# A change to a kernel

A Trainium2 kernel in Tile. Each change is traced through the code before it is run; then its result is given, and at the end why.

## The inputs

The reference program's inputs, by name, type and shape:

~~~text
L0_attn_hidden_states: float32 [16, 512, 128]
L0_attn_w_attn: float32 [384, 128]
L0_attn_b_attn: float32 [384]
L0_attn_w_proj: float32 [128, 128]
L0_attn_b_proj: float32 [128]
L0_ffn_Wg: float32 [128, 8]
L0_ffn_bg: float32 [8]
L0_ffn_W1: float32 [8, 128, 512]
L0_ffn_b1: float32 [8, 512]
L0_ffn_W2: float32 [8, 512, 128]
L0_ffn_b2: float32 [8, 128]
L1_attn_w_Q: float32 [128, 128]
L1_attn_w_K: float32 [128, 128]
L1_attn_w_V: float32 [128, 128]
L1_ffn_w_gate: float32 [352, 128]
L1_ffn_w_up: float32 [352, 128]
L1_ffn_w_down: float32 [128, 352]
~~~

## The kernel

This version passes the check below. Parts that the changes do not touch are left out, as marked.

~~~python
import math
from contextlib import ExitStack
import concourse.bass as bass
import concourse.tile as tile
from concourse import mybir
from concourse._compat import with_exitstack
F32 = mybir.dt.float32
BF16 = mybir.dt.bfloat16
I32 = mybir.dt.int32
F32R = mybir.dt.float32r
AF = mybir.ActivationFunctionType
ALU = mybir.AluOpType
AX = mybir.AxisListType
PSUM = bass.MemoryType.PSUM
P = 128
H = 16
D = 8
NI = 4
NS = 4
BLOCK = 16
EPS = 1e-5
MASKED = -float(2**30)
C_ID, C_MQ, C_MK, C_HM, C_ONE, C_REV, C_END = 0, 128, 256, 384, 388, 392, 400
# ... lines 24 to 49 left out
):
    nc = tc.nc
    B, S, E = x_in.shape
    NC = S // P
    NE, _, DFF = w1.shape
    NF = DFF // P
    TS = 512
    CAP = B * S + TS
    NT = 2 * B * S // TS + NE - 1
    ROW = E + 3
    I = w_gate.shape[0]
    SCALE = float(D) ** -0.5
    cp = ctx.enter_context(tc.tile_pool(name="const", bufs=1))
    cst = cp.tile([P, C_END], F32, name="cst")
    nc.sync.dma_start(out=cst, in_=consts)
    ident = cst[:, C_ID : C_ID + P]
    xs = []
    for b in range(B):
        xb = cp.tile([P, NC, E], F32, name=f"x{b}")
# ... lines 69 to 74 left out
    bv_sb = cp.tile([E, 1], F32, name="bv_sb")
# ... lines 76 to 93 left out
    ident_bf = cp.tile([P, P], BF16, name="ident_bf")
    nc.vector.tensor_copy(ident_bf, ident)
    mask_bf = cp.tile([P, 2, P], BF16, name="mask_bf")
    nc.vector.tensor_copy(
        mask_bf, cst[:, C_MQ : C_MQ + P].unsqueeze(1).to_broadcast([P, 2, P])
    )
    magic_bias = cp.tile([P, 1], F32, name="magic_bias")
    nc.gpsimd.memset(magic_bias, -1.5 * 2.0**22)
    mhalf = cp.tile([P, NC], F32, name="mhalf")
    nc.gpsimd.memset(mhalf, -0.5)
    ones = cp.tile([1, P], F32, name="ones")
    nc.gpsimd.memset(ones, 1.0)
    route = ctx.enter_context(tc.tile_pool(name="route", bufs=1, space=bass.MemoryType.DRAM))
    REST = CAP - TS
    x_rows = route.tile([NE * CAP + CAP, ROW], F32, name="x_rows")
    y_rows = route.tile([NT * TS, E], F32, name="y_rows")
    slots = cp.tile([P, B, 2, NC], I32, name="slots")
    backs = cp.tile([P, B, 2, NC], I32, name="backs")
    tri = cp.tile([P, 2, P], BF16, name="tri")
    nc.vector.tensor_scalar(tri[:, 0, :], cst[:, C_MQ : C_MQ + P], 0.0, None, ALU.is_lt)
    nc.vector.memset(tri[:, 1, :], 1.0)
    rev = cst[:, C_REV : C_REV + NE].unsqueeze(1)
    first = cp.tile([P, NE], F32, name="first")
    nc.vector.tensor_scalar(
        first, cst[:, C_REV : C_REV + NE], -float(CAP), float(NE * CAP), ALU.mult, ALU.add
    )
    free = cp.tile([P, NE], F32, name="free")
    nc.vector.tensor_copy(free, first)
    last = {}
    def in_order(ins, queue="pe", passing=False):
        if queue in last:
            tc.add_manual_dep(
                ins.ins, last[queue].name,
                mybir.DependencyInfo(
                    mybir.DependencyClass.NoSync, mybir.DependencyReason.DATA
                ),
                reason="in_order",
            )
# ... lines 132 to 137 stand in the diff
        mv = pool.tile([P, NC, 2], F32, tag="ln_mv", name="ln_mv")
        for c in range(NC):
            ins = nc.vector.bn_stats(st[:, c, :], xb[:, c, :])
            if turns:
                in_order(ins, queue="dve")
        for c in range(NC):
            nc.vector.bn_aggr(mv[:, c, :], st[:, c, :])
        ve = pool.tile([P, NC], F32, tag="ln_ve", name="ln_ve")
        nc.vector.tensor_scalar(ve, mv[:, :, 1], EPS, None, ALU.add)
        rstd = pool.tile([P, NC], F32, tag="ln_rstd", name="ln_rstd")
        in_order(nc.gpsimd.tensor_tensor(rstd, ve, mhalf, ALU.pow), queue="pool")
        nm = pool.tile([P, NC], F32, tag="ln_nm", name="ln_nm")
        nc.vector.tensor_scalar(nm, mv[:, :, 0], -1.0, None, ALU.mult)
        if xn is None:
            xn = pool.tile([P, NC, E], F32, tag="xn", name="xn")
        if by_act:
            nc.vector.tensor_tensor(nm, nm, rstd, ALU.mult)
            for c in range(NC):
                nc.scalar.activation(
                    xn[:, c, 0:E], xb[:, c, :], AF.Identity,
                    bias=nm[:, c : c + 1], scale=rstd[:, c : c + 1],
                )
            return xn
        for c in range(NC):
            ins = (by or nc.gpsimd).tensor_scalar(
                xn[:, c, 0:E],
                xb[:, c, :],
                nm[:, c : c + 1],
                rstd[:, c : c + 1],
                ALU.add,
                ALU.mult,
            )
            if by is None:
                in_order(ins, queue="pool")
        return xn
    def mm(out, lhsT, rhs, start=True, stop=True):
        return in_order(nc.tensor.matmul(out, lhsT, rhs, start=start, stop=stop))
# ... lines 175 to 177 left out
        ps = psum("ps_t")
# ... lines 179 to 183 left out
    def table(name, shape, dtype=F32):
        return cp.tile(shape, dtype, name=name)
    steps = table("steps", [P, 1, NT], I32)
    nc.gpsimd.iota(steps, pattern=[[0, 1], [1, NT]], base=0, channel_multiplier=0)
    stepf = table("stepf", [P, 1, NT])
    nc.vector.tensor_copy(stepf, steps)
    NK = B * S // TS
    marks = table("marks", [P, 1, NK])
    nc.vector.tensor_scalar(marks, stepf[:, :, 0:NK], float(TS), None, ALU.mult)
    held = table("held", [P, NE, 1])
    over = table("over", [P, NE, NK + 1])
    nc.vector.memset(over, 0.0)
    owned = table("owned", [P, NE, 1])
    level = table("level", [P, NK, 1])
    ends = table("ends", [P, 2, NK])
    kth = table("kth", [P, NT, 1])
    spot = table("spot", [P, NT, 1])
    who = table("who", [P, NT, 1])
    code = table("code", [P, NT])
    row = table("row", [P, NT])
    plan = table("plan", [1, 2, NT], I32)
    ends_at = table("ends_at", [1, NE], I32)
    zeros = table("zeros", [P, 1, ROW])
    nc.vector.memset(zeros, 0.0)
    def rows_of(t, at):
        return t[at, :].rearrange("(k p) e -> p k e", p=P)
# ... lines 210 to 267 stand in the diff
            ins = nc.sync.dma_start(
                out=rows_of(x_rows, bass.ds(at, n)), in_=zeros.to_broadcast([P, n // P, ROW])
# ... lines 270 to 275 stand in the diff
        def small(tag, n=NE, dtype=F32):
            t = pool.tile([P, 2 * NC, n], dtype, tag=tag, name=tag, bufs=1)
            return t[:, 0:M, :]
# ... lines 279 to 288 stand in the diff
            xnT = st["xnT"]
            if u == 0:
                st["lg"] = small("g_lg")
# ... lines 292 to 364 stand in the diff
                out_offset=bass.IndirectOffsetOnAxis(
                    ap=slots[:, b0 + u, k, c : c + 1], axis=0
                ),
                in_=st[u][:, c, :],
                in_offset=None,
            ), queue="pool", passing=True)
            tc.declare_no_dep(ins.ins, group="sent", reason="other rows")
# ... lines 372 to 381 stand in the diff
        pool = front
        keep = actx.enter_context(tc.tile_pool(name=f"keep{layer}", bufs=1))
        dram = actx.enter_context(
            tc.tile_pool(name=f"dram{layer}", bufs=2, space=bass.MemoryType.DRAM)
        )
        ps_s = actx.enter_context(tc.tile_pool(name=f"ps_s{layer}", bufs=2, space=PSUM))
        ring = {}
        def own_ring():
            ps_c = actx.enter_context(tc.tile_pool(name=f"ps_c{layer}", bufs=4, space=PSUM))
            ring["act"] = lambda name: ps_c.tile([P, S], F32, tag="c", name=name)
        if causal:
            own_ring()
        NP = 8
        NHF = 4
        NQK = 4
        def for_dve(name):
            return ps_s.tile([P, 2, S], F32, tag="s", name=name)
# ... lines 399 to 409 stand in the diff
                nc.sync.dma_start(
                    out=bp[64 * j : 64 * (j + 1), :],
# ... lines 412 to 426 stand in the diff
        )
# ... lines 428 to 487 stand in the diff
                st[t] = parts
            def spread(hf):
                n = (2 * b + hf) % NQK
                cols = slice(NHF * hf, NHF * (hf + 1))
                for dst, parts, order in ((qs[n], st[0], (0, 0, 1, 1)), (ks[n], st[1], (0, 1, 0, 1))):
                    for c in range(4):
                        nc.sync.dma_start(
                            out=dst[c::D].bitcast(F32), in_=parts[order[c]][:, cols, :]
                        )
                nc.sync.dma_start(out=qs[n][SM::SM_STEP].bitcast(F32), in_=zrow.rearrange("l o c p -> l o (c p)").to_broadcast([4, NHF, S]))
                mx = front.tile([P, NC, 2, NHF], F32, tag="mx", name="mx", bufs=3)
                halves[b, hf] = dict(q=qs[n], k=ks[n], mx=mx)
            def values():
                ps = for_act("ps_v")
                for c in range(NC):
                    cols = slice(c * P, (c + 1) * P)
                    mm(ps[:, cols], st["xnT"][:, cols], w_sb[:, 2 * E : 3 * E])
                va = vas[b % NV]
                nc.scalar.copy(
                    va.rearrange("p c h d -> p (c h) d")[:, :, 0:D],
# ... lines 508 to 513 stand in the diff
        def strip(j):
            return slice(64 * j, 64 * (j + 1))
        def row_max(b, g, c, pairs):
            hv = halves[b, g // 2]
            n = (c + 1) * P if causal else S
            ps = for_dve("ps_max")
            p0 = 2 * (g % 2) + pairs[0]
            m = len(pairs)
            for u in range(m):
                for j in range(2):
                    r = strip(j)
                    mm(
                        ps[:, j, u * n : (u + 1) * n],
                        hv["q"][r, p0 + u, c * P : (c + 1) * P], hv["k"][r, p0 + u, 0:n],
                        start=u == 0, stop=not causal,
                    )
            s4 = ps[:, :, 0 : m * n].rearrange("p j (u n) -> p j u n", u=m)
# ... lines 531 to 546 stand in the diff
            for c in range(NC):
                turn_to(ps[0:R, c * P : (c + 1) * P], flat[:, c, :])
            mT = front.tile([R, S], F32R, tag="mT", name="mT")
            nc.scalar.copy(mT, ps[0:R, :])
            for p in range(NHF):
                nc.sync.dma_start(
                    out=hv["q"][SM::SM_STEP, p, :].bitcast(F32), in_=mT[p::NHF, :].bitcast(F32)
                )
        def main_parts(b, g):
            hv = halves[b, g // 2]
            va = state[b]["va"]
            pts = {}
            acc = {}
            def score(kc, pairs):
                q0 = kc * P if causal else 0
# ... lines 562 to 572 left out
                for j, ps in enumerate(tiles):
                    pt = pool.tile([P, S], F32, tag="pt", name="pt", bufs=12)
                    nc.scalar.activation(pt[:, 0 : m * n], ps[:, 0 : m * n], AF.Exp, scale=SCALE)
                    if causal:
                        head = pt[:, 0 : m * n].rearrange("p (u n) -> p u n", u=m)[:, :, 0:P]
                        in_order(
                            nc.gpsimd.affine_select(
                                head, head, pattern=[[0, m], [1, P]], base=0,
                                channel_multiplier=-1, compare_op=ALU.is_ge, fill=0.0,
                            ),
                            queue="pool",
# ... lines 584 to 586 left out
            def attend(kc):
# ... lines 588 to 591 left out
                for i in range(2):
                    for j in range(2):
                        s = 2 * j + i
                        mm(
                            av[32 * s : 32 * (s + 1), q0:S],
                            va[:, kc, NP * j + 2 * g + i, :],
                            pts.pop((kc, i, j)),
                            start=kc == 0, stop=kc == NC - 1,
                        )
            def leave():
                t = pool.tile([P, S], F32, tag="av_sb", name="av_sb")
                nc.scalar.copy(t, acc.pop(0))
                return t
            return score, attend, leave
        def divide(b, g, t):
            st = state[b]
            if g == 0:
                st["at"] = pool.tile([P, NC, E], F32, tag="at", name="at")
            ps = for_dve("ps_d")[:, 0, :]
            for c in range(NC):
                cols = slice(c * P, (c + 1) * P)
# ... lines 613 to 621 stand in the diff
                ALU.mult,
            )
        def turn_back(b):
            if causal:
                state[b]["aT"] = transposed(pool, for_act, state[b]["at"], "aT", nc.scalar.copy)
        def finish(b):
            at = state[b]["at"]
            xf = xs[b].rearrange("p c e -> p (c e)")
            if causal:
                aT = state[b]["aT"]
                ps = for_dve("ps_o")[:, 0, :]
# ... lines 633 to 639 stand in the diff
                ), queue="pool")
            del state[b]
        LEAD = 3
        G = 4
        groups = [(b, g) for b in range(B) for g in range(G)]
        def parts(blocks):
            return [(0, 1)] if causal and 2 * blocks * P <= S else [(0,), (1,)]
        def max_steps(n):
            if n >= len(groups):
                return []
            b, g = groups[n]
            return [
                [(lambda c=c, u=u: row_max(b, g, c, u)) for u in parts(c + 1)]
                for c in reversed(range(NC))
# ... lines 654 to 676 stand in the diff
            hooks = {}
            def between(i, part, f):
                def run(misc):
                    ring["act"] = misc
                    f()
                hooks.setdefault((i, part), []).append(run)
            def start(b, i):
                norm, turn, q, k, first, values, second = prologue(b)
                between(i, 2, lambda: collect(front, b))
                between(i + 3, 0, norm)
                for m, f in enumerate((turn, q, k, first)):
                    between(i + 4 + m // 2, 2 * (m % 2), f)
# ... lines 689 to 694 stand in the diff
            rows = [f for n in range(LEAD) for fs in max_steps(n) for f in fs]
            for m, f in enumerate(rows):
                between(NE + 6 + m // 3, m % 3, f)
            m = 2 * len(rows) // 3
            between(NE + 6 + m // 3, m % 3, lambda: max_done(1))
            values, second = start(1, 2 * NE - 1)
            moe(hooks)
            pool = actx.enter_context(tc.tile_pool(name="scores", bufs=2))
            keep = actx.enter_context(tc.tile_pool(name="keep", bufs=1))
            own_ring()
            value_columns(1)
            strips(3)
            value_columns(2)
            ahead[1], ahead[2] = values, second
        behind, left = [], []
        gate = {}
        def gate_after(b, step):
            ng = 2 if b < B - 2 else 1
# ... lines 713 to 743 stand in the diff
                if now in ahead:
                    ahead.pop(now)()
                if kc == 2 and left:
                    bb, gg, t = left.pop(0)
                    divide(bb, gg, t)
                    if gg == G - 1:
                        later.setdefault(now + 1, []).append(lambda bb=bb: turn_back(bb))
                        later.setdefault(now + 2, []).append(lambda bb=bb: finish(bb))
                        if causal:
                            gate_after(bb, now + 2)
                for f in later.pop(now, []):
# ... lines 755 to 760 stand in the diff
            behind.append(lambda b=b, g=g, f=leave: left.append((b, g, f())))
            max_done(nxt, NC * (n + 1))
        while behind:
            behind.pop(0)()
        for bb, gg, t in left:
            divide(bb, gg, t)
            if gg == G - 1:
                turn_back(bb)
                finish(bb)
                if causal:
                    gate_after(bb, NC * len(groups))
# ... lines 772 to 777 stand in the diff
        nb = n // BLOCK
        width = width or n
        def blocks(t):
            return t.rearrange("p (n k) -> p n k", k=BLOCK)
        def tmp(tag):
            t = pool.tile([P, width], F32, tag=f"{tag}{width}", name=f"{tag}{n}", bufs=bufs)
            return t[0:parts, 0:n]
        def small(tag):
            t = pool.tile([P, nb, 1], F32, tag=f"{tag}{n}", name=f"{tag}{n}")
            return t[0:parts]
        mx = small("q_mx")
        nc.vector.tensor_reduce(mx, blocks(src), AX.X, ALU.max, apply_absolute_value=True)
        sc = small("q_sc")
        nc.vector.tensor_scalar(sc, mx, 1.0 / 6.0, 1e-12, ALU.mult, ALU.max)
# ... lines 792 to 794 left out
        wide = [parts, nb, BLOCK]
# ... lines 796 to 803 left out
        nc.scalar.activation(r, m, AF.Relu, bias=magic_bias[0:parts], scale=2.0**22)
# ... lines 805 to 808 left out
    def places_back(pool, b):
        NB = NK + 1
# ... lines 811 to 832 left out
        wide = [P, 2 * NC, NE * NB]
# ... lines 834 to 842 left out
        at = pool.tile(few, F32, tag="pb_at", name="pb_at", bufs=1)
# ... lines 844 to 847 left out
    def collect(pool, b):
        for k in range(2):
            got = pool.tile([P, NC, E], F32, tag="got", name="got")
            for c in range(NC):
                ins = in_order(nc.gpsimd.indirect_dma_start(
# ... lines 853 to 971 left out
        with tc.manual_schedule(engines={mybir.EngineType.SP}):
# ... lines 973 to 1000 left out
        st = {}
# ... lines 1002 to 1070 left out
def kernel(**inputs):
# ... lines 1072 to 1076 left out
    E = x.shape[-1]
# ... lines 1078 to 1101 left out
    arrays, args = {}, []
    for name, a in host.items():
        a = np.ascontiguousarray(a)
        arrays[f"in_{name}_dram"] = a
        args.append(
            nc.dram_tensor(
# ... lines 1108 to 1115 left out
~~~

## The check

Each version is built for the chip and then run in the instruction-level simulator with its race detector on. The run must end, and the outputs must be finite and agree with the reference within bounds. A version can fail by a data race, a semaphore race, a deadlock, NaN or inf, wrong values, a read of memory that it has not written, or a refusal by the build. The simulator fills memory that was never written with NaN and refuses most reads of bytes that still belong to an earlier tile. Tile gives a tile its slot at its first write; tiles of one tag take their slots in the order in which the code first writes them, while other ready work may be reordered; a deadlock over slots is found when the kernel is built. The race detector takes semaphore waits and drains, with what follows from them, as order. Queue order serves between TensorE's matmuls and transposes, except in the row-tile case below; on another engine it does not order a compute instruction's write after an earlier compute instruction's read, whatever the distance. It also counts as data races, when nothing orders them, two engines on one PSUM bank and 32-partition quadrant, reads included; two matmuls from different row tiles of one tiling mode into one bank and quadrant; and two Pool instructions in which different Q7 cores both read or both write the same 16 partitions, the cores being counted from each operand's start partition. A wait on an engine's compute instruction covers its earlier compute instructions. Most reads of SBUF or PSUM bytes last written under another tensor's name are refused, padding included.

## Change 1, to the kernel above

~~~diff
--- before.py
+++ after.py
@@ -132,6 +132,48 @@
         if not passing:
             last[queue] = ins.ins
         return ins
+    class Lane:
+        def __init__(self, engine, queue):
+            self.engine, self.queue = engine, queue
+        def __getattr__(self, name):
+            f = getattr(self.engine, name)
+            def call(*args, **kw):
+                ins = f(*args, **kw)
+                return in_order(ins, self.queue) if self.queue in strict else ins
+            return call
+    strict = set()
+    vec = Lane(nc.vector, "dve")
+    def layernorm_steps(pool, b, xn=None):
+        xb = xs[b]
+        st = {}
+        def stats():
+            t = pool.tile([P, NC, 6], F32, tag="ln_st", name="ln_st")
+            for c in range(NC):
+                vec.bn_stats(t[:, c, :], xb[:, c, :])
+            st["t"] = t
+        def moments():
+            mv = pool.tile([P, NC, 2], F32, tag="ln_mv", name="ln_mv")
+            for c in range(NC):
+                vec.bn_aggr(mv[:, c, :], st["t"][:, c, :])
+            ve = pool.tile([P, NC], F32, tag="ln_ve", name="ln_ve")
+            vec.tensor_scalar(ve, mv[:, :, 1], EPS, None, ALU.add)
+            rstd = pool.tile([P, NC], F32, tag="ln_rstd", name="ln_rstd")
+            in_order(nc.gpsimd.tensor_tensor(rstd, ve, mhalf, ALU.pow), queue="pool")
+            st["mv"], st["rstd"] = mv, rstd
+        def scale():
+            rstd = st["rstd"]
+            nm = pool.tile([P, NC], F32, tag="ln_nm", name="ln_nm")
+            vec.scalar_tensor_tensor(
+                nm, st["mv"][:, :, 0], -1.0, rstd, ALU.mult, ALU.mult
+            )
+            to = pool.tile([P, NC, E], F32, tag="xn", name="xn") if xn is None else xn()
+            for c in range(NC):
+                nc.scalar.activation(
+                    to[:, c, 0:E], xb[:, c, :], AF.Identity,
+                    bias=nm[:, c : c + 1], scale=rstd[:, c : c + 1],
+                )
+            return to
+        return stats, moments, scale
     def layernorm(pool, b, xn=None, by_act=False, by=None, turns=False):
         xb = xs[b]
         st = pool.tile([P, NC, 6], F32, tag="ln_st", name="ln_st")
@@ -210,58 +252,60 @@
     def summed(pair, n, at):
         u, d = 0, 1
         while d < n:
-            nc.vector.tensor_copy(at(1 - u, 0, d), at(u, 0, d))
-            nc.vector.tensor_tensor(at(1 - u, d, n), at(u, d, n), at(u, 0, n - d), ALU.add)
+            vec.tensor_copy(at(1 - u, 0, d), at(u, 0, d))
+            vec.tensor_tensor(at(1 - u, d, n), at(u, d, n), at(u, 0, n - d), ALU.add)
             u, d = 1 - u, 2 * d
         return u
     def plan_tiles(pool):
         past = pool.tile([P, NT, NK], BF16, name="past", tag="xg", bufs=3)
         has = pool.tile([P, 2, NT, NE], BF16, name="has", tag="xg", bufs=3)
-        nc.vector.tensor_tensor(held[:, :, 0], free, first, ALU.subtract)
-        nc.vector.tensor_tensor(
+        vec.tensor_tensor(held[:, :, 0], free, first, ALU.subtract)
+        vec.tensor_tensor(
             over[:, :, 0:NK], held.to_broadcast([P, NE, NK]), marks.to_broadcast([P, NE, NK]),
             ALU.is_gt,
         )
-        nc.vector.tensor_reduce(owned, over, AX.X, ALU.add)
-        nc.vector.tensor_reduce(
+        vec.tensor_reduce(owned, over, AX.X, ALU.add)
+        vec.tensor_reduce(
             level, over[:, :, 0:NK].rearrange("p e k -> p k e"), AX.X, ALU.add
         )
-        nc.vector.tensor_copy(ends[:, 0, :], level[:, :, 0])
+        vec.tensor_copy(ends[:, 0, :], level[:, :, 0])
         u = summed(ends, NK, lambda u, i, j: ends[:, u, i:j])
         sofar = ends[:, u, :]
         wide = [P, NT, NK]
         stept = stepf.rearrange("p o t -> p t o")
-        nc.vector.tensor_tensor(
+        vec.tensor_tensor(
             past, stept.to_broadcast(wide), sofar.unsqueeze(1).to_broadcast(wide), ALU.is_ge
         )
-        nc.vector.tensor_reduce(kth, past, AX.X, ALU.add)
-        nc.vector.tensor_tensor(
+        vec.tensor_reduce(kth, past, AX.X, ALU.add)
+        vec.tensor_tensor(
             past, past, level.rearrange("p k o -> p o k").to_broadcast(wide), ALU.mult
         )
-        nc.vector.tensor_reduce(spot, past, AX.X, ALU.add)
-        nc.vector.tensor_tensor(spot, stept, spot, ALU.subtract)
+        vec.tensor_reduce(spot, past, AX.X, ALU.add)
+        vec.tensor_tensor(spot, stept, spot, ALU.subtract)
         wide = [P, NT, NE]
-        nc.vector.tensor_tensor(
+        vec.tensor_tensor(
             has[:, 0], owned.rearrange("p e o -> p o e").to_broadcast(wide),
             kth.to_broadcast(wide), ALU.is_gt,
         )
         v = summed(has, NE, lambda u, i, j: has[:, u, :, i:j])
-        nc.vector.tensor_tensor(has[:, v], has[:, v], spot.to_broadcast(wide), ALU.is_le)
-        nc.vector.tensor_reduce(who, has[:, v], AX.X, ALU.add)
-        nc.vector.tensor_scalar(row, who[:, :, 0], float(CAP), None, ALU.mult)
-        nc.vector.scalar_tensor_tensor(row, kth[:, :, 0], float(TS), row, ALU.mult, ALU.add)
-        nc.vector.tensor_copy(plan[:, 0, :], row[0:1, :])
-        nc.vector.tensor_scalar(code, who[:, :, 0], -1.0, float(NE), ALU.mult, ALU.add)
-        nc.vector.tensor_scalar(who, who, float(NE - 1), None, ALU.min)
-        nc.vector.tensor_copy(plan[:, 1, :], who[0:1, :, 0])
-    def clear():
-        nc.vector.tensor_copy(ends_at, free[0:1, :])
+        vec.tensor_tensor(has[:, v], has[:, v], spot.to_broadcast(wide), ALU.is_le)
+        vec.tensor_reduce(who, has[:, v], AX.X, ALU.add)
+        vec.tensor_scalar(row, who[:, :, 0], float(CAP), None, ALU.mult)
+        vec.scalar_tensor_tensor(row, kth[:, :, 0], float(TS), row, ALU.mult, ALU.add)
+        vec.tensor_copy(plan[:, 0, :], row[0:1, :])
+        vec.tensor_scalar(code, who[:, :, 0], -1.0, float(NE), ALU.mult, ALU.add)
+        vec.tensor_scalar(who, who, float(NE - 1), None, ALU.min)
+        vec.tensor_copy(plan[:, 1, :], who[0:1, :, 0])
+    def clear_steps():
         n = 2 * S + TS
-        at = NE * CAP + REST
-        nc.sync.dma_start(
-            out=rows_of(x_rows, slice(at, at + TS)), in_=zeros.to_broadcast([P, TS // P, ROW])
-        )
-        for e in range(NE):
+        def rest():
+            vec.tensor_copy(ends_at, free[0:1, :])
+            at = NE * CAP + REST
+            nc.sync.dma_start(
+                out=rows_of(x_rows, slice(at, at + TS)),
+                in_=zeros.to_broadcast([P, TS // P, ROW]),
+            )
+        def region(e):
             at = nc.sync.value_load(
                 ends_at[0:1, e : e + 1], min_val=e * CAP, max_val=(e + 1) * CAP - n
             )
@@ -270,6 +314,7 @@
             )
             tc.declare_no_dep(ins.ins, group="sent", reason="other rows")
             tc.add_to_no_dep_group("cleared", ins.ins)
+        return [rest] + [lambda e=e: region(e) for e in range(NE)]
     def gate_steps(pool, for_act, for_dve, b0, NG):
         M = NG * NC
         st = {}
@@ -279,10 +324,11 @@
         def bc(t):
             return t.to_broadcast([P, M, NE])
         revs = rev.to_broadcast([P, M, NE])
+        def rows_tile(u):
+            st[u] = pool.tile([P, NC, ROW], F32, tag="xg", name="xg", bufs=3)
+            return st[u]
         def norm(u):
-            xg = pool.tile([P, NC, ROW], F32, tag="xg", name="xg", bufs=3)
-            layernorm(pool, b0 + u, xg, by=nc.vector)
-            st[u] = xg
+            return layernorm_steps(pool, b0 + u, lambda: rows_tile(u))
         def turned(u):
             st["xnT"] = transposed(pool, for_act, st[u], "xnT", nc.scalar.copy)
         def logits(u):
@@ -292,73 +338,86 @@
             ps = for_dve("ps_g")[:, 0, 0 : NC * NE]
             for c in range(NC):
                 mm(ps[:, c * NE : (c + 1) * NE], xnT[:, c * P : (c + 1) * P], wg_sb)
-            nc.vector.tensor_tensor(
+            vec.tensor_tensor(
                 st["lg"][:, u * NC : (u + 1) * NC, :],
                 ps.rearrange("p (c e) -> p c e", e=NE),
                 bg_bc.to_broadcast([P, NC, NE]),
                 ALU.add,
             )
-        def first_largest(p, k):
+        def marked(p, k):
             m = small(f"g_m{k}", 1)
-            nc.vector.tensor_reduce(m, p, AX.X, ALU.max)
+            vec.tensor_reduce(m, p, AX.X, ALU.max)
             eq = small("g_eq")
-            nc.vector.tensor_tensor(eq, p, bc(m), ALU.is_equal)
-            nc.vector.tensor_tensor(eq, eq, revs, ALU.mult)
+            vec.tensor_tensor(eq, p, bc(m), ALU.is_equal)
+            vec.tensor_tensor(eq, eq, revs, ALU.mult)
+            st["m", k], st["eq"] = m, eq
+        def placed(k):
             r = small(f"g_r{k}", 1)
-            nc.vector.tensor_reduce(r, eq, AX.X, ALU.max)
+            vec.tensor_reduce(r, st["eq"], AX.X, ALU.max)
             oh = small(f"g_oh{k}")
-            nc.vector.tensor_tensor(oh, revs, bc(r), ALU.is_equal)
-            return m, r, oh
-        def choose():
+            vec.tensor_tensor(oh, revs, bc(r), ALU.is_equal)
+            st["r", k], st["o", k] = r, oh
+        def first_of_two():
+            marked(st["lg"], 1)
+            placed(1)
+        def second_of_two():
             lg = st["lg"]
-            m = small("g_m0", 1)
-            nc.vector.tensor_reduce(m, lg, AX.X, ALU.max)
-            nc.vector.tensor_tensor(lg, lg, bc(m), ALU.subtract)
-            p = small("g_p")
-            nc.scalar.activation(p, lg, AF.Exp)
-            s = small("g_s", 1)
-            nc.vector.tensor_reduce(s, p, AX.X, ALU.add)
-            r = small("g_r", 1)
-            nc.vector.reciprocal(r, s)
-            nc.vector.tensor_tensor(p, p, bc(r), ALU.mult)
-            m1, r1, o1 = first_largest(p, 1)
-            p2 = small("g_p2")
-            nc.vector.scalar_tensor_tensor(p2, o1, -4.0, p, ALU.mult, ALU.add)
-            m2, _, o2 = first_largest(p2, 2)
+            vec.scalar_tensor_tensor(lg, st["o", 1], MASKED, lg, ALU.mult, ALU.add)
+            marked(lg, 2)
+        def both():
+            placed(2)
+            t = small("g_both", dtype=BF16)
+            vec.tensor_tensor(t, st["o", 1], st["o", 2], ALU.add)
             d = small("g_d", 1)
-            nc.vector.tensor_tensor(d, m1, m2, ALU.add)
-            nc.vector.reciprocal(d, d)
-            nc.vector.tensor_tensor(m1, m1, m2, ALU.subtract)
-            nc.vector.tensor_tensor(m1, m1, d, ALU.mult)
-            nc.vector.tensor_tensor(m2, m2, d, ALU.mult)
+            vec.tensor_tensor(d, st["m", 2], st["m", 1], ALU.subtract)
+            nc.scalar.activation(d, d, AF.Exp)
+            st["both"], st["d"] = t, d
+        def place():
+            t = st["both"]
+            ps = for_dve("ps_n")[:, 0, 0 : (M + 1) * NE]
+            mm(ps[:, 0 : M * NE], tri[:, 0, :], t.rearrange("p m e -> p (m e)"), stop=False)
+            p3 = ps.rearrange("p (m e) -> p m e", e=NE)
+            for m in range(M):
+                n = max(M - 1 - m, 1)
+                mm(
+                    p3[:, m + 1 : m + 1 + n, :], tri[:, 1, :],
+                    t[:, m : m + 1, :].to_broadcast([P, n, NE]),
+                    start=False, stop=m == M - 1,
+                )
+            st["p3"] = p3
+        def taken():
+            p3 = st["p3"]
+            pos = small("g_eq")
+            vec.tensor_tensor(pos, p3[:, 0:M, :], free.unsqueeze(1).to_broadcast([P, M, NE]), ALU.add)
+            vec.tensor_tensor(free, pos[:, M - 1, :], p3[:, M, :], ALU.add)
+            st["pos"] = pos
+        def slot(k):
+            o = st["o", k]
+            vec.tensor_tensor(o, o, st["pos"], ALU.mult)
+            r = small(f"g_at{k}", 1)
+            vec.tensor_reduce(r, o, AX.X, ALU.add)
+            vec.tensor_copy(
+                slots[:, b0 : b0 + NG, k - 1, :], r.rearrange("p (u c) o -> p u (c o)", u=NG)
+            )
+        def shares():
+            d = st["d"]
+            w = small("g_w", 1)
+            vec.tensor_scalar(w, d, 1.0, None, ALU.add)
+            vec.reciprocal(w, w)
+            vec.tensor_tensor(d, d, w, ALU.mult)
+            st["w"] = w
+        def fill():
+            w, d = st["w"], st["d"]
             for u in range(NG):
-                for k, t in enumerate((r1, m1, m2)):
-                    nc.vector.tensor_copy(
-                        st[u][:, :, E + k : E + k + 1], t[:, u * NC : (u + 1) * NC, :]
-                    )
-            st["o"] = o1, o2
-        def place():
-            o1, o2 = st["o"]
-            both = small("g_both", dtype=BF16)
-            nc.vector.tensor_tensor(both, o1, o2, ALU.add)
-            ps = for_dve("ps_n")
-            flat = both.rearrange("p m e -> p (m e)")
-            for k in range(2):
-                mm(ps[:, k, 0 : M * NE], tri[:, k, :], flat)
-            before, total = (
-                ps[:, k, 0 : M * NE].rearrange("p (m e) -> p m e", e=NE) for k in range(2)
-            )
-            pos = small("g_pos")
-            for m in range(M):
-                nc.vector.tensor_tensor(pos[:, m, :], before[:, m, :], free, ALU.add)
-                nc.vector.tensor_tensor(free, free, total[:, m, :], ALU.add)
-            for k, o in enumerate((o1, o2)):
-                nc.vector.tensor_tensor(o, o, pos, ALU.mult)
-                r = small(f"g_at{k}", 1)
-                nc.vector.tensor_reduce(r, o, AX.X, ALU.add)
-                nc.vector.tensor_copy(
-                    slots[:, b0 : b0 + NG, k, :], r.rearrange("p (u c) o -> p u (c o)", u=NG)
-                )
+                at = slice(u * NC, (u + 1) * NC)
+                to = st[u]
+                vec.tensor_tensor(to[:, :, E + 1 : E + 2], w[:, at], d[:, at], ALU.subtract)
+                vec.tensor_copy(to[:, :, E + 2 : E + 3], d[:, at])
+                vec.tensor_copy(to[:, :, E : E + 1], st["r", 1][:, at])
+        choices = [
+            first_of_two, second_of_two, both, place, lambda: (taken(), slot(1)),
+            lambda: (slot(2), shares()), fill,
+        ]
         def send(u, k, c):
             ins = in_order(nc.gpsimd.indirect_dma_start(
                 out=x_rows[:, :],
@@ -372,10 +431,14 @@
             tc.add_to_no_dep_group("sent", ins.ins)
             if b0 + u < B - 2:
                 tc.declare_no_dep(ins.ins, group="cleared", reason="other rows")
-        return norm, turned, logits, choose, place, send
+        return norm, turned, logits, choices, send
     SM, SM_STEP = 4, 32
     def attention(layer):
         causal = layer == 0
+        if causal:
+            strict.add("dve")
+        else:
+            strict.clear()
         w_sb = wqkv_sb if causal else w1q_sb
         actx = ExitStack()
         front = actx.enter_context(tc.tile_pool(name=f"attn{layer}", bufs=2))
@@ -399,11 +462,12 @@
         def for_act(name):
             return ring["act"](name)
         wp = keep.tile([E, 2, E], F32, name="wp")
-        for t in range(2):
-            nc.vector.tensor_copy(
-                wp[:, t, :].rearrange("e (j d p) -> e j d p", j=2, d=D),
-                w_sb[:, t * E : (t + 1) * E].rearrange("e (j p d) -> e j d p", j=2, d=D),
-            )
+        def weights_turned():
+            for t in range(2):
+                vec.tensor_copy(
+                    wp[:, t, :].rearrange("e (j d p) -> e j d p", j=2, d=D),
+                    w_sb[:, t * E : (t + 1) * E].rearrange("e (j p d) -> e j d p", j=2, d=D),
+                )
         if causal:
             bp = keep.tile([E, 2], F32, name="bp")
             for j in range(2):
@@ -412,15 +476,16 @@
                     in_=bqk[64 * j : 64 * (j + 1), :].rearrange("(p d) t -> d p t", d=D),
                 )
             bv_bc = keep.tile([E, P], F32, name="bv_bc")
-            nc.vector.tensor_copy(bv_bc, bv_sb.to_broadcast([E, P]))
+            vec.tensor_copy(bv_bc, bv_sb.to_broadcast([E, P]))
             ps = for_dve("ps_b")[:, 0, 0:P]
             mm(ps, bv_bc, wproj_sb, stop=False)
             mm(ps, ones, bproj_sb, start=False)
             b_bc = keep.tile([P, 1, E], F32, name="b_bc")
-            nc.vector.tensor_copy(b_bc[:, 0, :], ps)
+            vec.tensor_copy(b_bc[:, 0, :], ps)
         pat = keep.tile([P, 1], F32, name="pat")
-        nc.vector.tensor_reduce(pat, ident[:, SM::SM_STEP], AX.X, ALU.add)
-        nc.vector.tensor_scalar(pat, pat, -1.0, None, ALU.mult)
+        def pattern():
+            vec.tensor_reduce(pat, ident[:, SM::SM_STEP], AX.X, ALU.add)
+            vec.tensor_scalar(pat, pat, -1.0, None, ALU.mult)
         zrow = dram.tile([4, 1, NC, P], F32, name="zrow", tag="zrow", bufs=1)
         nc.sync.dma_start(
             out=zrow[:, 0], in_=zeros[0:4, :, 0:P].to_broadcast([4, NC, P])
@@ -428,60 +493,53 @@
         qs, ks, vas = [], [], []
         def strips(n):
             q = keep.tile([P, NHF, S], F32R, name=f"q{n}")
-            nc.gpsimd.memset(q.bitcast(F32), 0.0)
+            in_order(nc.gpsimd.memset(q.bitcast(F32), 0.0), queue="pool")
             k = keep.tile([P, NHF, S], F32R, name=f"k{n}")
-            nc.vector.tensor_copy(
+            vec.tensor_copy(
                 k.rearrange("p n s -> p (n s)"), pat.to_broadcast([P, NHF * S])
             )
             qs.append(q)
             ks.append(k)
         def value_columns(n):
             va = keep.tile([P, NC, H, 32], F32, name=f"va{n}")
-            nc.gpsimd.memset(va, 0.0)
-            nc.gpsimd.memset(va[:, :, :, D : D + 1], 1.0)
+            in_order(nc.gpsimd.memset(va, 0.0), queue="pool")
+            in_order(nc.gpsimd.memset(va[:, :, :, D : D + 1], 1.0), queue="pool")
             vas.append(va)
         NV = 3
-        first_ones = (NQK, NV) if causal else (3, 1)
-        for n in range(first_ones[0]):
-            strips(n)
-        for n in range(first_ones[1]):
-            value_columns(n)
         state = {}
         halves = {}
         def prologue(b):
             st = {}
             def norm():
-                st["xn"] = layernorm(
-                    front, b, by=nc.vector if causal else None, turns=not causal
-                )
-                if causal:
-                    in_order(nc.gpsimd.tensor_tensor(
-                        xs[b], xs[b], b_bc.to_broadcast([P, NC, E]), ALU.add
-                    ), queue="pool")
+                st["xn"] = layernorm(front, b, turns=True)
             def turn():
                 st["xnT"] = transposed(front, for_act, st["xn"], "xnT", nc.scalar.copy)
             def split(t):
                 ps = for_act("ps_qk")
                 mm(ps, wp[:, t, :], st["xnT"])
-                full = front.tile([P, S], F32, tag="full", name=f"full{t}", bufs=1)
                 hi = front.tile([P, S], F32R, tag="hi", name=f"hi{t}")
                 lo = front.tile([P, S], F32R, tag="lo", name=f"lo{t}")
+                st["split", t] = ps, hi, lo
                 if causal:
-                    bias = bp[:, t : t + 1]
-                    nc.scalar.activation(full, ps, AF.Identity, bias=bias)
-                    nc.scalar.activation(hi, ps, AF.Identity, bias=bias)
-                else:
-                    nc.scalar.copy(full, ps)
-                    nc.scalar.copy(hi, ps)
-                if causal:
-                    nc.vector.tensor_tensor(lo, full, hi.bitcast(F32), ALU.subtract)
-                else:
-                    in_order(
-                        nc.gpsimd.tensor_tensor(lo, full, hi.bitcast(F32), ALU.subtract),
-                        queue="pool",
-                    )
+                    nc.scalar.activation(hi, ps, AF.Identity, bias=bp[:, t : t + 1])
+                    return
+                full = front.tile([P, S], F32, tag="full", name=f"full{t}", bufs=1)
+                nc.scalar.copy(full, ps)
+                nc.scalar.copy(hi, ps)
+                in_order(
+                    nc.gpsimd.tensor_tensor(lo, full, hi.bitcast(F32), ALU.subtract),
+                    queue="pool",
+                )
+                parted(t)
+            def low(t):
+                ps, hi, lo = st["split", t]
+                vec.scalar_tensor_tensor(
+                    lo, ps, bp[:, t : t + 1], hi.bitcast(F32), ALU.add, ALU.subtract
+                )
+                parted(t)
+            def parted(t):
                 parts = []
-                for u, part in enumerate((hi, lo)):
+                for u, part in enumerate(st["split", t][1:]):
                     d = dram.tile([P, S], F32, tag=f"d{t}{u}", name=f"d{t}{u}")
                     nc.sync.dma_start(out=d, in_=part.bitcast(F32))
                     parts.append(d.rearrange("(a p) n -> a p n", p=NP))
@@ -508,6 +566,20 @@
                     ps.rearrange("p (n d) -> p n d", d=D),
                 )
                 state[b] = dict(va=va)
+            if causal:
+                stats, moments, scale = layernorm_steps(front, b)
+                def scaled():
+                    st["xn"] = scale()
+                def biased():
+                    in_order(nc.gpsimd.tensor_tensor(
+                        xs[b], xs[b], b_bc.to_broadcast([P, NC, E]), ALU.add
+                    ), queue="pool")
+                return dict(
+                    stats=stats, moments=moments, scale=scaled, turn=turn, biased=biased,
+                    q=lambda: split(0), q_low=lambda: low(0), k=lambda: split(1),
+                    k_low=lambda: low(1), first=lambda: spread(0), values=values,
+                    second=lambda: spread(1),
+                )
             return norm, turn, lambda: split(0), lambda: split(1), lambda: spread(0), values, (
                 lambda: spread(1)
             )
@@ -531,16 +603,21 @@
             if causal:
                 for j in range(2):
                     mm(s4[:, j, :, n - P : n], ident_bf, mask_bf[:, 0:m, :], start=False)
-            ins = nc.vector.tensor_reduce(hv["mx"][:, c, :, p0 : p0 + m], s4, AX.X, ALU.max)
-            if not causal:
-                in_order(ins, queue="dve")
+            in_order(
+                nc.vector.tensor_reduce(hv["mx"][:, c, :, p0 : p0 + m], s4, AX.X, ALU.max),
+                queue="dve",
+            )
+        def part_max(b, hf):
+            hv = halves[b, hf]
+            ml = front.tile([P, NC, 2, 2, NHF], F32R, tag="ml", name="ml")
+            vec.tensor_copy(ml[:, :, :, 0, :], hv["mx"])
+            vec.tensor_tensor(
+                ml[:, :, :, 1, :], hv["mx"], ml[:, :, :, 0, :].bitcast(F32), ALU.subtract
+            )
+            hv["ml"] = ml
         def put_max(b, hf):
             hv = halves[b, hf]
-            ml = front.tile([P, NC, 2, 2, NHF], F32R, tag="ml", name="ml")
-            nc.vector.tensor_copy(ml[:, :, :, 0, :], hv["mx"])
-            nc.vector.tensor_tensor(
-                ml[:, :, :, 1, :], hv["mx"], ml[:, :, :, 0, :].bitcast(F32), ALU.subtract
-            )
+            ml = hv.pop("ml")
             ps = for_act("ps_mx")
             flat = ml.rearrange("p c j l n -> p c (j l n)").bitcast(F32)
             R = 4 * NHF
@@ -613,9 +690,9 @@
                 turn_to(ps[:, cols], t[:, cols])
             p3 = ps.rearrange("p (n k) -> p n k", k=32)
             rec = pool.tile([P, NC * 4, 1], F32, tag="rec", name="rec")
-            nc.vector.reciprocal(rec, p3[:, :, D : D + 1])
+            vec.reciprocal(rec, p3[:, :, D : D + 1])
             at = st["at"].rearrange("p c (j n d) -> p (c j) (n d)", j=2, d=D)
-            nc.vector.tensor_tensor(
+            vec.tensor_tensor(
                 at[:, :, 2 * D * g : 2 * D * (g + 1)].rearrange("p m (i d) -> p m i d", d=D),
                 p3[:, :, 0:D].rearrange("p (m i) d -> p m i d", i=2),
                 rec.rearrange("p (m i) o -> p m i o", i=2).to_broadcast([P, NC * 2, 2, D]),
@@ -633,7 +710,7 @@
                 for c in range(NC):
                     cols = slice(c * P, (c + 1) * P)
                     mm(ps[:, cols], aT[:, cols], wproj_sb)
-                nc.vector.tensor_tensor(xf, xf, ps, ALU.add)
+                vec.tensor_tensor(xf, xf, ps, ALU.add)
             else:
                 in_order(nc.gpsimd.tensor_tensor(
                     xf, xf, at.rearrange("p c e -> p (c e)"), ALU.add
@@ -654,23 +731,44 @@
             ]
         def max_done(n, step=None):
             if n < len(groups) and n % 2 == 1:
-                f = lambda: put_max(groups[n][0], (n % G) // 2)
+                at = groups[n][0], (n % G) // 2
                 if step is None:
-                    f()
+                    part_max(*at)
+                    put_max(*at)
                 else:
-                    later.setdefault(step, []).append(f)
-        later = {}
+                    soon.setdefault(step, []).append(lambda: part_max(*at))
+                    later.setdefault(step, []).append(lambda: put_max(*at))
+        soon, later, last_of = {}, {}, {}
         ahead = {}
         if causal:
-            for f in prologue(0):
-                f()
+            weights_turned()
+            pattern()
+            pro = [prologue(0), prologue(1)]
+            def run(b, *names):
+                for name in names:
+                    pro[b][name]()
+            run(0, "stats", "moments")
+            strips(0)
+            run(0, "scale", "turn", "q", "q_low", "k", "k_low", "first")
+            run(1, "stats", "moments")
+            value_columns(0)
+            run(0, "values", "biased")
+            strips(1)
+            run(0, "second")
+            run(1, "scale", "turn", "q", "q_low", "k", "k_low")
+            strips(2)
+            run(1, "first")
+            value_columns(1)
+            run(1, "values", "biased")
+            strips(3)
+            run(1, "second")
             for n in range(LEAD):
                 for fs in max_steps(n):
                     for f in fs:
                         f()
+                if n == 2:
+                    value_columns(2)
                 max_done(n)
-            for f in prologue(1):
-                f()
         else:
             for b in range(2, B):
                 later.setdefault(NC * (G * b - 6) - 8, []).append(lambda b=b: collect(front, b))
@@ -689,6 +787,11 @@
                 return values, second
             for b in range(B):
                 between(2 + 2 * b, 0, lambda b=b: places_back(front, b))
+            between(0, 2, weights_turned)
+            between(0, 2, pattern)
+            for n in range(3):
+                between(1 + n, 2, lambda n=n: strips(n))
+            between(4, 2, lambda: value_columns(0))
             values, second = start(0, NE - 1)
             between(NE + 5, 0, values)
             between(NE + 5, 2, second)
@@ -713,31 +816,47 @@
             u = b % ng
             if u == 0:
                 gate[0] = gate_steps(pool, for_act, for_dve, b, ng)
-            norm, turned, logits, choose, place, send = gate[0]
-            todo = [(1, lambda: norm(u)), (3, lambda: turned(u)), (4, lambda: logits(u))]
+            norm, turned, logits, choices, send = gate[0]
+            stats, moments, scale = norm(u)
+            todo = [
+                (1, stats), (2, moments), (3, scale), (4, lambda: turned(u)), (5, lambda: logits(u))
+            ]
             if u == ng - 1:
                 rows = [(v, k, c) for v in range(ng) for k in range(2) for c in range(NC)]
-                todo += [(5, choose), (7, place)]
+                todo += [(5 + m // (3 - ng), f) for m, f in enumerate(choices)]
+                start = 5 + len(choices) // (3 - ng)
+                if b == B - 1:
+                    todo.append((start, lambda: plan_tiles(pool)))
+                todo += [(start + 1 + m, lambda r=r: send(*r)) for m, r in enumerate(rows)]
                 if b == B - 3:
-                    todo.append((8, clear))
-                if b == B - 1:
-                    todo.append((7, lambda: plan_tiles(pool)))
-                todo += [(9 + m, lambda r=r: send(*r)) for m, r in enumerate(rows)]
+                    todo += [(start + 1 + m, f) for m, f in enumerate(clear_steps())]
             for d, f in todo:
                 later.setdefault(step + d, []).append(f)
         for n, (b, g) in enumerate(groups):
             nxt = n + LEAD
             if nxt % G == 1 and nxt // G + 1 < B:
-                *first, second = prologue(nxt // G + 1)
-                for m, f in enumerate(first):
-                    ahead[NC * n + m] = f
-                ahead[NC * (n + 2)] = second
+                if causal:
+                    p = prologue(nxt // G + 1)
+                    for names, at in (
+                        (("stats",), 0), (("turn",), 4), (("q",), 5), (("k",), 6),
+                        (("values",), 7), (("first", "second"), 8), (("biased",), 9),
+                    ):
+                        ahead[NC * n + at] = lambda p=p, names=names: [p[name]() for name in names]
+                    for name, at in (("moments", 1), ("scale", 3), ("q_low", 6), ("k_low", 7)):
+                        last_of[NC * n + at] = p[name]
+                else:
+                    *first, second = prologue(nxt // G + 1)
+                    for m, f in enumerate(first):
+                        ahead[NC * n + m] = f
+                    ahead[NC * (n + 2)] = second
             steps = max_steps(nxt)
             score, attend, leave = main_parts(b, g)
             for kc in range(NC):
                 now = NC * n + kc
                 maxima = steps.pop(0) if steps else []
                 scores = [lambda u=u: score(kc, u) for u in parts(NC - kc)]
+                for f in soon.pop(now, []):
+                    f()
                 if maxima:
                     maxima.pop(0)()
                 scores.pop(0)()
@@ -755,6 +874,8 @@
                     f()
                 for f in maxima + scores:
                     f()
+                if now in last_of:
+                    last_of.pop(now)()
                 while behind:
                     behind.pop(0)()
                 behind.append(lambda kc=kc, f=attend: f(kc))
@@ -772,6 +893,7 @@
         for step in sorted(later):
             for f in later[step]:
                 f()
+        assert not soon and not ahead and not last_of
         actx.close()
     MAGIC = 1.5 * 2.0**22
     def quantized(pool, src, parts, n, dst, width=None, bufs=None):
~~~

### Trace

**Step 1. Hunks in order, no judgement.**
- `Lane`, `strict`, `vec`, `layernorm_steps`: DVE calls chained while "dve" is in `strict`; layernorm in three parts; tags `ln_*`, `xn`.
- `summed`, `plan_tiles`: `nc.vector` becomes `vec`.
- `clear` becomes `clear_steps`: one `rest`, then one `region(e)` per expert.
- `gate_steps`: `rows_tile` (tag `xg`, 3 buffers), seven `choices`; softmax replaced by logits and one exponential; `place` is rewritten with one PSUM tile of `(M + 1) * NE` columns.
- `attention`: weights, pattern, strips and value columns become delayed calls; `split` gains `low`; `put_max` loses `part_max`; `soon`, `last_of` added.
- Main loop and `gate_after`: new step numbers.

**Step 2. Sizes.** `kc == 2` is used, and `ps_s` tiles are `[P, 2, S]`. With S = 512, NC = 4. The gate takes `ng = 2 if b < B - 2 else 1`, so M is 8 or 4. `C_REV` to `C_END` holds 8 columns, so NE is at most 8, and `(M + 1) * NE` is at most 72 fp32 columns, inside one bank.

**Step 3. Does the DVE chain deadlock over the two `s` slots?** For ng = 2, `place` is at step 5 + 3 = 8 and `taken` at 9. Between them the leftover `maxima` of step 8 and the first of step 9 each take an `s` tile, and their reduces are chained in front of `taken`. `place` holds one slot; the row maxima can cycle through the other, since each is released by its own reduce. At `kc == 2`, `divide` takes one as well, released by its `vec` reads. Slots come from a free pool, so no second holder persists. For ng = 1, `place` is at 6 and `taken` at 7, the same shape. No cycle found.

**Step 4. `xg` lifetime.** For ng = 2, start = 5 + 7 = 12, sends at 13 to 28. Inside the main loop a block's gate comes 16 steps after the one before. The next pair's first `scale` is at +19 (third buffer) and its second at +35, after send 28. For b = B-1, `fill` and `plan_tiles` share step 8; `past` and `has` take two buffers beside the last rows tile, and the sends of B-2 ended by then. Three buffers suffice.

**Step 5. Operands of the new arithmetic.** `low` reads `ps` (PSUM), a pointer scalar and `hi` (SBUF): one PSUM tensor input. `taken` reads PSUM as one input in each instruction. `shares` gives w = 1/(1+e), d = e/(1+e), and `fill` writes w - d = (1-e)/(1+e) and d. Before, the columns were (p1-p2)/(p1+p2) and p2/(p1+p2). These agree. `MASKED` times the one-hot pushes out the first choice, as -4 did.

**Step 6. Accumulation flags of `place`.** The first matmul has start and covers blocks 0 to M-1. By the Trainium skill's PSUM page that clears the written-bits over the whole bank, so the first later matmul onto block M overwrites and the others add. No stale PSUM is read.

**Step 7. What do the blocks hold?** `n = max(M - 1 - m, 1)`, output `p3[:, m + 1 : m + 1 + n, :]`. With M = 8:
- m = 0: n = 7, blocks 1 to 7 get the total of chunk 0.
- m = 3: n = 4, blocks 4 to 7 get the total of chunk 3.
- m = 6: n = 1, block 7.
- m = 7: n = max(0, 1) = 1, block 8 gets the total of chunk 7.

So block j ≤ 7 holds before_j(p) plus the totals of chunks 0 to j-1. Block 8 holds the total of chunk 7 alone.

**Step 8. Is `free` still the running end of each expert?** `vec.tensor_tensor(free, pos[:, M - 1, :], p3[:, M, :], ALU.add)`. pos[7] is free + totals 0 to 6 + before_7(p). Adding total 7 yields free + all totals + before_7(p). The removed code added only totals.

before_7(p) must be zero for this to agree. `tri[:, 0, :]` is `C_MQ < 0`, the causal mask that `mm(..., ident_bf, mask_bf...)` adds to scores with query on the partition. It is 1 where column exceeds row, so the matmul gives partition p the count among rows before p. That is zero at p = 0 and close to the whole chunk total at p = 127. Block M is made with `tri[:, 1, :]`, all ones, which does not cancel it. For a chunk of 128 tokens with two choices and NE = 8, the excess at p = 127 is around 32 rows. From the second gate group on, `free` differs by partition.

**Step 9. Consequence for the second group.** Chunk 0 gets position F + before_7(p) + new_before(p). Its T0 tokens spread over a span wider than T0. Chunk 1 begins no lower than F + T0. Hence rows in [F, F + T0) that chunk 0 skips are written by no send, and chunk 0's overshoot can meet chunk 1's rows. The excess accumulates group by group.

**Step 10. Are the gaps cleared?** `clear_steps` runs for `b == B - 3`, and `region` starts at `ends_at`, copied from `free[0:1, :]`, where the excess is zero, so it starts at the true end. Rows below that are not zeroed. The hook `between(NE + 6 + m // 3, ...)` runs m to 23, so up to NE + 13; with NT = 2B + NE - 1 tiles that suggests B = 8, though the call loop is left out. Then groups (2,3) and (4,5) leave gaps in rows that nothing wrote, and the plan, taken from partition 0, still counts those rows as held. The tile loads would fetch NaN.

**Step 11. Other effects.** Colliding rows are written by different indirect DMAs in group "sent", declared `reason="other rows"`, which is no longer true; overshoot beyond `free[0]` also meets the clears, again declared independent. Those could be reported as DRAM races if the detector follows the real rows. `held` and `over` now differ by partition, so any use of them in `places_back` would mislead the gather; its lines are left out. With a smaller B the gaps could be zeroed and the result would be merely wrong.

**Step 12. Weighing.** The remaining hunks mostly reorder work, and no slot cycle or illegal operand was found. The fault in `taken` is certain on every schedule: the row count carries the in-chunk prefix. Its likely appearances are NaN from never-written routing rows, then a race between sends, then finite wrong values. The forecast is failure, with NaN the likeliest form.

Verdict before the run: it produces NaN or inf (chance of passing: 6 in 100).

### Result

The version failed with a data race.

~~~text
RaceCondition: Single-core race (core 0)
WRITE(x_rows_125) without proper synchronization with prior op WRITE(x_rows_125) that updates DMASW5_49 to 48, but this WRITE only waited on DMASW5_49 >= 32. Both are SDMA packets (numbered per (queue, engine) ring, over the whole run, in the order their producers registered them): prior is packet #21 on SWDGE queue 0 (qPoolDynamic) engine 8; current is packet #22 on SWDGE queue 0 (qPoolDynamic) engine 0: different SDMA engines of one queue, and nothing but a waited semaphore orders packets across engines. Remedy: wait the earlier DMA's semaphore before issuing the later one, or keep every pac [cut]
Prior Instruction I-4028 :  PL DMACopy wait:S[DMASW5_49]>=32 out=[dt.float32@x_rows_125_set:[[131, 78336], [1, 131]]] in=[dt.float32@xg_2841_set:[[524, 128], [1, 131]], dt.int32@slots_127_set+16:[[128, 128], [1, 1]], R[Pool_last_index_4026]] queue=qPoolDynamic mode=Copy oob_is_err=True cce_op=AluOpType.bypass single_packet=False ant_dge_precooked=False  update:S[DMASW5_49]+=16
Current Instruction I-4080 :  PL DMACopy wait:S[DMASW6_49]>=32 out=[dt.float32@x_rows_125_set:[[131, 78336], [1, 131]]] in=[dt.float32@xg_2841_set+131:[[524, 128], [1, 131]], dt.int32@slots_127_set+17:[[128, 128], [1, 1]], R[Pool_last_index_4078]] queue=qPoolDynamic mode=Copy oob_is_err=True cce_op=AluOpType.bypass single_packet=False ant_dge_precooked=False  update:S[DMASW6_49]+=16
~~~

## Trying a fix

Steps 8, 9 and 11 found it. Offsets `slots_127_set+16` and `+17`, with eight slots per block, are block 2, k = 0, chunks 0 and 1: the second group, whose `free` already carries before_7(p). The remedy is cut. A repair needs block M to total every chunk.

~~~diff
--- before.py
+++ after.py
@@ -378,10 +378,10 @@
             mm(ps[:, 0 : M * NE], tri[:, 0, :], t.rearrange("p m e -> p (m e)"), stop=False)
             p3 = ps.rearrange("p (m e) -> p m e", e=NE)
-            for m in range(M):
-                n = max(M - 1 - m, 1)
+            for m in reversed(range(M)):
+                n = M - m
                 mm(
                     p3[:, m + 1 : m + 1 + n, :], tri[:, 1, :],
                     t[:, m : m + 1, :].to_broadcast([P, n, NE]),
-                    start=False, stop=m == M - 1,
+                    start=False, stop=m == 0,
                 )
             st["p3"] = p3
@@ -390,5 +390,5 @@
             pos = small("g_eq")
             vec.tensor_tensor(pos, p3[:, 0:M, :], free.unsqueeze(1).to_broadcast([P, M, NE]), ALU.add)
-            vec.tensor_tensor(free, pos[:, M - 1, :], p3[:, M, :], ALU.add)
+            vec.tensor_tensor(free, free, p3[:, M, :], ALU.add)
             st["pos"] = pos
         def slot(k):
~~~

Block M now sums totals 0 to M-1, so `free` stays equal on all partitions and the sends get distinct rows below the cleared ones. Reversed order writes block M first, onto clear bits; each later matmul then adds throughout. PSUM tiles, matmul count and DVE order stay as they were. The risk is a second fault, hidden in the later clears, the plan or the new gate weights, which the stopped run did not reach. Chance of passing: 82 in 100.

The patched version passed the check.

The run confirms that a `free` equal on all partitions removes the race; the patched version was not run on a chip. The patch cures the fault and gives up no overlap. The reversed order was not tested alone. "Needs" is too strong: a separate all-ones product, as removed, would also serve. "Below the cleared ones" fails for blocks B-2 and B-1: they send into cleared rows, in order after the clears. The stopped run had reached the new gate weights, since `fill` writes them into the rows that these sends carry; what it had not reached is the comparison of the outputs.

## Why change 1 failed

Declaring scatters independent rests on their rows being distinct. Here the prefix counts across all partitions from one start, so the carried offset must be equal on every partition and count every row placed before. The removed code added only all-ones totals to `free`, which kept it so.

A chip would be harmed (not run): one of two tokens sharing a row is lost, whichever write lands last. The Trainium skill's DMA page says that nothing orders DMAs across the 16 engines.

The trace in hindsight. Steps 7 to 9 found the cause and even the colliding chunks. Step 12 misranked its effects, putting "NaN from never-written routing rows" ahead of a race. `send` for the second group runs in attention 0, whereas the plan is built only at `b == B - 1`, so the overlapping writes come long before any tile that the plan directs. Step 11 left open whether the detector follows the real rows; the message answers that it objects to these two sends despite the declaration.

Step 10's "suggests B = 8" is false. `x_rows` has 78336 rows of 131 and `slots` has 128 entries per partition; with CAP = B·S + 512 and NC = 4 these give B = 16, S = 512, NE = 8. The hook numbers it used give at most a lower bound: a hook at NE + 13 needs NT of at least NE + 14, so B of at least 8. Groups starting at blocks 2 to 12, not only (2,3) and (4,5), would then have left gaps below the rows where the clears start. The gaps and the clash with the clears are the same fault; the patched version has neither, since its `free` is uniform again.

To carry over. When a running offset is rebuilt from a prefix plus totals, check that the value carried to the next group is the full total, the same on every partition across which the prefix counts. If it is not, look first at the scatters declared independent for writing "other rows", which here run before any reader.
